# A change to a kernel

A Trainium2 kernel in Tile for eight cores. Each change is traced through the code before it is run; then its result is given, and at the end why.

## The inputs

From the reference program:

~~~python
kernel_name = 'mk_macaron_d1_jaxref_r4_d84acc'
~~~

The reference program's inputs, by name, type and shape, before any split over the cores:

~~~text
L0_attn_u: bfloat16 [2, 2048, 512]
L0_attn_W_in: bfloat16 [1160, 512]
L0_attn_conv_w: bfloat16 [640, 1, 4]
L0_attn_conv_b: bfloat16 [640]
L0_attn_W_out: bfloat16 [512, 512]
L0_attn_A_log: bfloat16 [8]
L0_attn_D_param: bfloat16 [8]
L0_attn_dt_bias: bfloat16 [8]
L0_ffn_W_up: bfloat16 [2048, 512]
L0_ffn_W_gate: bfloat16 [2048, 512]
L0_ffn_W_down: bfloat16 [512, 2048]
~~~

## The kernel

This version passes the check below.

~~~python
from contextlib import ExitStack
import ml_dtypes
import numpy as np
import concourse.bass as bass
from concourse import mybir
from concourse.libnrt import PhysicalAddress, get_dma_mask_from_physical, logical_to_physical_core_id
F32 = mybir.dt.float32
BF = mybir.dt.bfloat16
HF = mybir.dt.float16
ALU = mybir.AluOpType
ACTF = mybir.ActivationFunctionType
AX = mybir.AxisListType
GROUP = [list(range(8))]
LN_EPS = 1e-5
Q_EPS = 1e-8
def input_shard_spec():
    eight = ("core_a", "core_b", "hbm")
    return {
        "L0_attn_u": (None, eight, None),
        "L0_ffn_W_up": (eight, None),
        "L0_ffn_W_gate": (eight, None),
        "L0_attn_W_in": (eight, None),
        "L0_attn_W_out": (eight, None),
    }
def _tables():
    bf = ml_dtypes.bfloat16
    k, m = np.meshgrid(np.arange(128), np.arange(128), indexing="ij")
    triu = (k <= m).astype(np.float32)
    tril = (k > m).astype(np.float32)
    ones = np.ones((128, 128), np.float32)
    dupb = (k == m % 64).astype(np.float32)
    dupc = (k == 64 + m % 64).astype(np.float32)
    c16 = np.concatenate([tril, triu, ones], axis=1).astype(np.float16)
    cbf = np.concatenate([triu, dupb, dupc], axis=1).astype(bf)
    trep = np.repeat(triu[:, :, None], 16, axis=2).reshape(128, 2048).astype(np.float16)
    hot = np.zeros((16, 2, 4, 128), np.float32)
    for blk in range(2):
        for q in range(4):
            for h in range(2):
                hot[blk * 8 + 2 * q + h, blk, q, h * 64:h * 64 + 64] = 1.0
    hot = hot.reshape(16, 1024).astype(bf)
    per_core = np.zeros((8, 80), np.float32)
    for r in range(8):
        if r > 0:
            per_core[r, r - 1] = 1.0
        for s in range(8):
            per_core[r, 72 + s] = 0.0 if s < r else -1e30
            for u in range(8):
                per_core[r, 8 + s * 8 + u] = 1.0 if s < u < r else 0.0
    return c16, cbf, trep, hot, per_core
def kernel(tc, ins, outs):
    nc = tc.nc
    out = outs[0]
    c16_np, cbf_np, trep_np, hot_np, core_np = _tables()
    c16_d = nc.inline_tensor(c16_np, name="c16_table")
    cbf_d = nc.inline_tensor(cbf_np, name="cbf_table")
    trep_d = nc.inline_tensor(trep_np, name="trep_table")
    hot_d = nc.inline_tensor(hot_np, name="hot_table")
    core_d = nc.inline_tensor(core_np, name="core_table")
    def after(late, early):
        tc.add_manual_dep(late.ins, early.ins.name,
                          mybir.DependencyInfo(mybir.DependencyClass.Sync, mybir.DependencyReason.DATA), reason="order")
    def bc(ap, shape):
        return ap.to_broadcast(shape)
    es = ExitStack()
    with es:
        sb = es.enter_context(tc.sbuf_pool(name="persist", bufs=1))
        wk = es.enter_context(tc.sbuf_pool(name="work", bufs=3))
        w1 = es.enter_context(tc.sbuf_pool(name="work1", bufs=1))
        wk3 = es.enter_context(tc.sbuf_pool(name="work3", bufs=3))
        es.enter_context(tc.manual_schedule(engines={mybir.EngineType.PE, mybir.EngineType.Activation, mybir.EngineType.DVE, mybir.EngineType.Pool}))
        pu = es.enter_context(tc.psum_pool(name="pu", bufs=3))
        pm = es.enter_context(tc.psum_pool(name="pm", bufs=3))
        py = es.enter_context(tc.psum_pool(name="py", bufs=2))
        wu = sb.tile([128, 2, 512], BF, name="wu")
        wg = sb.tile([128, 2, 512], BF, name="wg")
        wd = sb.tile([128, 4, 8, 32], BF, name="wd")
        x0 = [sb.tile([128, 2, 512], BF, name=f"x0_{b}") for b in range(2)]
        idb_t = sb.tile([128, 128], BF, name="idb")
        idb = idb_t[:]
        u_in = ins["L0_attn_u"]
        nc.sync.dma_start(out=wu[:], in_=ins["L0_ffn_W_up"][:, :].rearrange("(t p) d -> p t d", p=128))
        nc.gpsimd.memset(idb, 0.0)
        nc.gpsimd.affine_select(out=idb, in_=idb, compare_op=ALU.not_equal, fill=1.0, base=0, pattern=[[-1, 128]], channel_multiplier=1)
        nc.sync.dma_start(out=wg[:], in_=ins["L0_ffn_W_gate"][:, :].rearrange("(t p) d -> p t d", p=128))
        nc.sync.dma_start(out=x0[0][:], in_=u_in[0].rearrange("(t p) d -> p t d", p=128))
        nc.sync.dma_start(out=x0[1][:], in_=u_in[1].rearrange("(t p) d -> p t d", p=128))
        w_in = ins["L0_attn_W_in"]
        wi = w1.tile([128, 2, 512], BF, name="wi", tag="AR")
        wo = w1.tile([64, 512], BF, name="wo", tag="Ed")
        nc.sync.dma_start(out=wi[:, 0, :], in_=w_in[0:128, :])
        nc.sync.dma_start(out=wi[0:18, 1, :], in_=w_in[127:145, :])
        nc.sync.dma_start(out=wo[:], in_=ins["L0_attn_W_out"][:, :])
        pid = nc.sync.partition_id()
        wd_v = ins["L0_ffn_W_down"][:, :].rearrange("(k p) (c j i) -> j k p c i", p=128, j=8, i=32)[bass.ds(pid, 1)]
        for k in range(4):
            nc.sync.dma_start(out=wd[:, k], in_=wd_v[:, k].rearrange("o p c i -> (o p) c i"))
        neg_half = sb.tile([128, 1], F32, name="neg_half")
        nc.gpsimd.memset(neg_half[:], -0.5)
        mean32 = sb.tile([128, 128], F32, name="mean32")
        nc.gpsimd.memset(mean32[:], 2.0 ** -21)
        onesr = sb.tile([1, 256], BF, name="onesr")
        nc.gpsimd.memset(onesr[:], 1.0)
        SBS = [[sb.tile([128, 4, 128], BF, name=f"SBS{b}{c}") for c in range(2)] for b in range(2)]
        for t in SBS[0] + SBS[1]:
            nc.gpsimd.memset(t[:], 0.0)
        part = sb.tile([128, 2, 3], F32, name="part")
        part2 = sb.tile([128, 3], F32, name="part2")
        nc.vector.memset(part[:, :, 2], Q_EPS * 2.0 ** 10)
        nc.vector.memset(part2[:, 2:3], Q_EPS * 2.0 ** 10)
        warm = sb.tile([128, 1], F32, name="warm")
        nc.scalar.activation(out=warm[:], in_=neg_half[:], func=ACTF.Silu)
        mm = nc.tensor.matmul
        def ln_stats(src, ti):
            st = wk3.tile([128, 6], F32, name="ln_st")
            mv = wk3.tile([128, 2], F32, name="ln_mv")
            rs = wk3.tile([128, 1], F32, name="ln_rs")
            nc.vector.bn_stats(st[:], src[:, ti, :])
            nc.vector.bn_aggr(mv[:], st[:])
            nc.vector.tensor_scalar(out=rs[:], in0=mv[:, 1:2], scalar1=LN_EPS, scalar2=None, op0=ALU.add)
            nc.gpsimd.tensor_tensor(out=rs[:], in0=rs[:], in1=neg_half[:], op=ALU.pow)
            return mv, rs
        def ln_norm(src, ti, stats):
            mv, rs = stats
            xn = wk3.tile([128, 512], BF, name="ln_xn")
            nc.vector.tensor_scalar(out=xn[:], in0=src[:, ti, :], scalar1=mv[:, 0:1], scalar2=rs[:],
                                    op0=ALU.subtract, op1=ALU.mult)
            return xn
        def ln_T(xn, ti, xnT):
            ps = pm.tile([128, 4, 128], BF, name="ps_m")
            for k in range(4):
                nc.tensor.transpose(ps[:, k, :], xn[:, k * 128:(k + 1) * 128], idb)
            nc.scalar.copy(out=xnT[:, :, ti * 128:(ti + 1) * 128], in_=ps[:])
        def ln_both(src):
            stats = [ln_stats(src, ti) for ti in range(2)]
            return [ln_norm(src, ti, stats[ti]) for ti in range(2)]
        W = [sb.tile([128, 8, 32, 8], BF, name=f"W{j}") for j in range(8)]
        DT = [sb.tile([128, 8, 512], BF, name=f"DT{a}") for a in range(2)]
        scl = sb.tile([128, 2], F32, name="scl")
        cout = sb.tile([128, 1], F32, name="cout")
        class Ffn:
            def __init__(self, xT, res, dst, hook=None, mid=None):
                self.xT, self.res, self.dst, self.hook, self.mid = xT, res, dst, hook, mid
                self.h = wk.tile([128, 16, 256], BF, name="h")
                self.todo = [(self.up, i) for i in range(16)] + [(self.down, i) for i in range(8)]
                self.pending = []
            def up(self, i):
                j, a = i // 2, i % 2
                ps = pu.tile([128, 2, 256], F32, name="ps_u")
                for g in range(2):
                    for k in range(4):
                        mm(ps[:, g, :], lhsT=W[j][:].rearrange("p r i m -> p (r i) m")[:, 128 * a:128 * a + 128, 4 * g + k],
                           rhs=self.xT[:, k, :], start=(k == 0), stop=(k == 3))
                def epi():
                    sl = wk3.tile([128, 256], BF, name="sl")
                    nc.scalar.activation(out=sl[:], in_=ps[:, 0, :], func=ACTF.Silu, scale=scl[:, 0:1])
                    nc.vector.tensor_tensor(out=self.h[:, i, :], in0=sl[:], in1=ps[:, 1, :], op=ALU.mult)
                return epi
            def down(self, i):
                ti, part4 = i // 4, i % 4
                if part4 == 0:
                    self.ps = pu.tile([128, 512], F32, name="ps_u")
                ps = self.ps
                for n in range(4 * part4, 4 * part4 + 4):
                    a, j = n // 8, n % 8
                    mm(ps[:], lhsT=self.h[:, 2 * j + a, ti * 128:(ti + 1) * 128], rhs=DT[a][:, j, :], start=(n == 0), stop=(n == 15))
                if part4 < 3:
                    return self.mid if i == 5 else None
                def epi():
                    nc.vector.scalar_tensor_tensor(out=self.dst[:, ti, :], in0=ps[:], scalar=cout[:], in1=self.res[:, ti, :],
                                                   op0=ALU.mult, op1=ALU.add)
                    if self.hook:
                        self.hook(ti)
                return epi
            def flush(self):
                while self.pending:
                    self.pending.pop(0)()
            def fill(self, n, hold=False):
                for _ in range(n):
                    if not self.todo:
                        break
                    f, i = self.todo.pop(0)
                    if f == self.down and i == 0:
                        self.flush()
                    new = f(i)
                    if not hold:
                        self.flush()
                    if new:
                        self.pending.append(new)
        wiS = sb.tile([128, 145, 4], BF, name="wiS")
        woS = sb.tile([128, 4, 64], BF, name="woS")
        WI = sb.tile([128, 8, 145, 4], BF, name="WI")
        WO = sb.tile([128, 8, 4, 64], BF, name="WO")
        WIv = WI[:].rearrange("p r i k -> p (r i) k")
        cwb = sb.tile([128, 5, 4], BF, name="cwb")
        cbr = sb.tile([1, 896], BF, name="cbr")
        hv = sb.tile([128, 3, 8], BF, name="hv")
        core = sb.tile([128, 80], F32, name="core")
        c16 = sb.tile([128, 384], HF, name="c16")
        cbf = sb.tile([128, 384], BF, name="cbf")
        trep = sb.tile([128, 128, 16], HF, name="trep")
        hot = sb.tile([16, 2, 4, 128], BF, name="hot")
        conv_b = ins["L0_attn_conv_b"]
        def row(ap):
            return ap.rearrange("(o f) -> o f", o=1)
        early = [
            (cwb[:], ins["L0_attn_conv_w"][:, :, :].rearrange("(f p) o j -> p f (o j)", p=128)),
            (hv[:, 0, :], ins["L0_attn_A_log"][:].partition_broadcast(128)),
            (hv[:, 1, :], ins["L0_attn_dt_bias"][:].partition_broadcast(128)),
            (hv[:, 2, :], ins["L0_attn_D_param"][:].partition_broadcast(128)),
            (cbf[:], cbf_d[:, :]),
        ]
        recp = sb.tile([128, 8, 6], F32, name="recp")
        recp2 = sb.tile([128, 8, 3], F32, name="recp2")
        thr = sb.tile([128, 2], F32, name="thr")
        sd = sb.tile([128, 1], F32, name="sd")
        junk = w1.tile([128, 1024], BF, name="junk", tag="Mm")
        for w, g, cut in ((wu, 0, 384), (wg, 1, 464)):
            flat = w[:].rearrange("p t d -> p (t d)")
            nc.vector.tensor_reduce(out=part[:, g, 0:1], in_=flat[:, 0:cut], axis=AX.X, op=ALU.add, apply_absolute_value=True)
            nc.scalar.activation(out=junk[:, cut:1024], in_=flat[:, cut:1024], func=ACTF.Abs, accum_out=part[:, g, 1:2])
        xnT = [sb.tile([128, 4, 256], BF, name=f"xnT{b}") for b in range(2)]
        qt = [sb.tile([128, 32, 8], BF, name=f"q{j}") for j in range(8)]
        qd = [sb.tile([128, 512], BF, name=f"qd{a}") for a in range(2)]
        x1 = [sb.tile([128, 2, 512], F32, name=f"x1_{b}") for b in range(2)]
        x2 = x1
        x3 = [sb.tile([128, 2, 512], BF, name=f"x3_{b}") for b in range(2)]
        x1stats = {}
        def hook1(b):
            def f(ti):
                x1stats[b, ti] = ln_stats(x1[b], ti)
            def mid():
                ln_T(ln_norm(x1[b], 0, x1stats[b, 0]), 0, xmTs[b])
            return f, mid
        F10 = Ffn(xnT[0], x0[0], x1[0], *hook1(0))
        def warm_up(n):
            ps = pu.tile([128, 512], F32, name="ps_u")
            for _ in range(n):
                mm(ps[:], lhsT=idb, rhs=wu[:, 0, :], start=True, stop=True)
        shared = [recp[:], recp2[:], WI[:], WO[:]] + [t[:] for t in W] + [t[:] for t in DT]
        pw = [py.tile([128, 8, 4, 32], BF, name="ps_y") for _ in range(2)]
        for w, p in ((wu, pw[0]), (wg, pw[1])):
            for t in range(2):
                for k in range(4):
                    nc.tensor.transpose(p[:, 4 * t:4 * t + 4, k, :], w[:, t, k * 128:(k + 1) * 128], idb)
        with tc.collective(replica_groups=GROUP, shared_outs=shared, sems=14) as cc:
            sems = list(cc.sems)
            def gather(dst, src, sem, pattern):
                n = cc.remote_dma_broadcast_einops(dst, src, remote_sem=sems[sem], repeat=pattern)
                cc.wait_inc(sems[sem], n, acquire=[dst])
            gather(recp[:], part[:].rearrange("p g k -> p (g k)"), 0, "R p f -> S p R f")
            stats0 = [ln_stats(x0[0], 0)]
            pwS = [w1.tile([128, 8, 4, 32], BF, name="pwS", tag=("rec", "snd_")[g]) for g in range(2)]
            def to_sbuf(t):
                for g in range(2):
                    nc.scalar.copy(out=pwS[g][:, 4 * t:4 * t + 4], in_=pw[g][:, 4 * t:4 * t + 4])
            to_sbuf(0)
            lsum = sb.tile([128, 4], F32, name="lsum")
            nc.scalar.activation(out=junk[:, 0:512], in_=x0[0][:, 1, :], func=ACTF.Identity, accum_out=lsum[:, 0:1])
            nc.gpsimd.tensor_scalar(out=lsum[:, 1:2], in0=lsum[:, 0:1], scalar1=-1.0 / 512, scalar2=None, op0=ALU.mult)
            nc.scalar.activation(out=junk[:, 0:512], in_=x0[0][:, 1, :], func=ACTF.Square, bias=lsum[:, 1:2], accum_out=lsum[:, 2:3])
            nc.gpsimd.tensor_scalar(out=lsum[:, 3:4], in0=lsum[:, 2:3], scalar1=1.0 / 512, scalar2=LN_EPS, op0=ALU.mult, op1=ALU.add)
            nc.gpsimd.tensor_tensor(out=lsum[:, 3:4], in0=lsum[:, 3:4], in1=neg_half[:], op=ALU.pow)
            to_sbuf(1)
            warm_up(2)
            ps0 = pm.tile([128, 48], F32, name="ps_m")
            mm(ps0[:], lhsT=mean32[:], rhs=recp[:].rearrange("p r k -> p (r k)"), start=True, stop=True)
            warm_up(4)
            nc.vector.tensor_reduce(out=thr[:], in_=ps0[:].rearrange("p (r g k) -> p g r k", r=8, k=3), axis=AX.XY, op=ALU.add)
            below = {}
            def below_of(j0, j1):
                for g in range(2):
                    a = w1.tile([128, j1 - j0, 4, 32], BF, name="qa", tag=("Ch", "xw")[g])
                    nc.vector.tensor_scalar(out=a[:], in0=pwS[g][:, j0:j1], scalar1=thr[:, g:g + 1], scalar2=0.0, op0=ALU.add, op1=ALU.is_lt)
                    for j in range(j0, j1):
                        below[g, j] = a[:, j - j0]
            def piece(j):
                for g in range(2):
                    last = nc.vector.scalar_tensor_tensor(out=qt[j][:, :, 4 * g:4 * g + 4].rearrange("p i k -> p k i"), in0=pwS[g][:, j],
                                                          scalar=thr[:, g:g + 1], in1=below[g, j], op0=ALU.is_gt, op1=ALU.subtract)
                gather(W[j][:], qt[j][:], 1 + j, "R p i m -> S p R i m")
                return last
            below_of(0, 1)
            piece(0)
            xn = [ln_norm(x0[0], 0, stats0[0])]
            ln_T(xn[0], 0, xnT[0])
            xn.append(wk3.tile([128, 512], BF, name="ln_xn"))
            nc.vector.tensor_scalar(out=xn[1][:], in0=x0[0][:, 1, :], scalar1=lsum[:, 1:2], scalar2=lsum[:, 3:4], op0=ALU.add, op1=ALU.mult)
            ln_T(xn[1], 1, xnT[0])
            ps = pm.tile([128, 4, 146], BF, name="ps_m")
            for k in range(4):
                nc.tensor.transpose(ps[:, k, 0:128], wi[:, 0, k * 128:(k + 1) * 128], idb)
                nc.tensor.transpose(ps[:, k, 128:146], wi[0:18, 1, k * 128:(k + 1) * 128], idb[0:18, 0:18])
            nc.scalar.copy(out=wiS[:, 0:128, :], in_=ps[:, :, 0:128].rearrange("p k i -> p i k"))
            nc.scalar.copy(out=wiS[:, 128:145, :], in_=ps[:, :, 129:146].rearrange("p k i -> p i k"))
            ps = pm.tile([128, 4, 64], BF, name="ps_m")
            for k in range(4):
                nc.tensor.transpose(ps[:, k, :], wo[:, k * 128:(k + 1) * 128], idb[0:64, 0:64])
            nc.scalar.copy(out=woS[:], in_=ps[:])
            below_of(1, 2)
            piece(1)
            nc.vector.tensor_scalar(out=scl[:], in0=thr[:], scalar1=2.0, scalar2=None, op0=ALU.mult)
            below_of(2, 4)
            piece(2)
            F10.fill(1)
            piece(3)
            below_of(4, 8)
            F10.fill(1)
            piece(4)
            F10.fill(1)
            wd_flat = wd[:].rearrange("p k c i -> p (k c i)")
            piece(5)
            F10.fill(1)
            nc.scalar.activation(out=junk[:, 0:512], in_=wd_flat[:, 0:512], func=ACTF.Abs, accum_out=part2[:, 0:1])
            F10.fill(1)
            nc.scalar.activation(out=junk[:, 512:1024], in_=wd_flat[:, 512:1024], func=ACTF.Abs, accum_out=part2[:, 1:2])
            gather(recp2[:], part2[:], 9, "R p f -> S p R f")
            piece(6)
            F10.fill(1)
            q7_done = piece(7)
            for dst, src in early:
                after(nc.sync.dma_start(out=dst, in_=src), q7_done)
            F10.fill(2)
            ps0 = pm.tile([128, 24], F32, name="ps_m")
            mm(ps0[:], lhsT=mean32[:], rhs=recp2[:].rearrange("p r k -> p (r k)"), start=True, stop=True)
            pwd = py.tile([128, 2, 512], BF, name="ps_y")
            for a in range(2):
                for k in range(4):
                    nc.tensor.transpose(pwd[:, a, k * 128:(k + 1) * 128], wd[:, k, 4 * a:4 * a + 4, :].rearrange("p c i -> p (c i)"), idb)
            nc.vector.tensor_reduce(out=sd[:], in_=ps0[:], axis=AX.X, op=ALU.add)
            nc.vector.tensor_tensor(out=cout[:], in0=scl[:, 1:2], in1=sd[:], op=ALU.mult)
            F10.fill(1)
            t = []
            for a in range(2):
                t.append(w1.tile([128, 512], BF, name="qa4", tag=("Ch", "xw")[a]))
                nc.vector.tensor_scalar(out=t[a][:], in0=pwd[:, a, :], scalar1=sd[:], scalar2=0.0, op0=ALU.add, op1=ALU.is_lt)
            for a in range(2):
                last_q = nc.vector.scalar_tensor_tensor(out=qd[a][:], in0=pwd[:, a, :], scalar=sd[:], in1=t[a][:],
                                                        op0=ALU.is_gt, op1=ALU.subtract)
                gather(DT[a][:], qd[a][:], 10 + a, "R p d -> S p R d")
                F10.fill(1)
            gather(WI[:], wiS[:], 12, "R p i k -> S p R i k")
            gather(WO[:], woS[:], 13, "R p f d -> S p R f d")
        F10.fill(1)
        stats0 = [ln_stats(x0[1], ti) for ti in range(2)]
        F10.fill(2)
        late = [
            (cbr[:, 0:512], row(conv_b[0:512])),
            (cbr[:, 640:704], row(conv_b[512:576])),
            (cbr[:, 704:768], row(conv_b[512:576])),
            (cbr[:, 768:832], row(conv_b[576:640])),
            (cbr[:, 832:896], row(conv_b[576:640])),
            (core[:], core_d[bass.ds(pid, 1), :].rearrange("o k -> (o k)").partition_broadcast(128)),
            (c16[:], c16_d[:, :]),
            (trep[:], trep_d[:, :].rearrange("p (t c) -> p t c", c=16)),
            (hot[:], hot_d[:, :].rearrange("p (b q m) -> p b q m", b=2, q=4)),
        ]
        for dst, src in late:
            after(nc.sync.dma_start(out=dst, in_=src), last_q)
        triub, dupb, dupc = (cbf[:, i * 128:(i + 1) * 128] for i in range(3))
        tril16, triu16, ones16 = (c16[:, i * 128:(i + 1) * 128] for i in range(3))
        A2 = sb.tile([128, 2, 8], F32, name="A2")
        dtb = sb.tile([128, 2, 8], F32, name="dtb")
        dg = sb.tile([128, 16, 128], BF, name="dg")
        dgB = sb.tile([128, 4, 128], BF, name="dgB")
        dgC = sb.tile([128, 4, 128], BF, name="dgC")
        Dcol = sb.tile([128, 4], BF, name="Dcol")
        cwf = cwb[:].rearrange("p f j -> p (f j)")
        for i in range(0, 16, 4):
            nc.gpsimd.tensor_tensor(out=dg[:, i:i + 4, :], in0=bc(idb.unsqueeze(1), [128, 4, 128]),
                                    in1=bc(cwf[:, i:i + 4].unsqueeze(2), [128, 4, 128]), op=ALU.mult)
        nc.gpsimd.tensor_tensor(out=dgB[:], in0=bc(dupb.unsqueeze(1), [128, 4, 128]),
                                in1=bc(cwf[:, 16:20].unsqueeze(2), [128, 4, 128]), op=ALU.mult)
        nc.gpsimd.tensor_tensor(out=dgC[:], in0=bc(dupc.unsqueeze(1), [128, 4, 128]),
                                in1=bc(cwf[:, 16:20].unsqueeze(2), [128, 4, 128]), op=ALU.mult)
        F10.fill(1)
        xn = [ln_norm(x0[1], ti, stats0[ti]) for ti in range(2)]
        F10.fill(2)
        cbc = sb.tile([128, 6], F32, name="cbc")
        halves = [(hh, slice(hh * 64, hh * 64 + 64)) for hh in range(2)]
        xmTs = [w1.tile([128, 4, 256], BF, name=f"xmT{b}") for b in range(2)]
        F10.fill(2)
        for ti in range(2):
            ln_T(xn[ti], ti, xnT[1])
        F10.fill(24)
        F10.flush()
        for hh, hs in halves:
            nc.vector.tensor_copy(out=Dcol[hs, :], in_=hv[hs, 2, :].rearrange("p (q h) -> p h q", h=2)[:, hh])
        for c in range(2):
            nc.scalar.activation(out=A2[:, c, :], in_=hv[:, 0, :], func=ACTF.Exp)
            nc.vector.tensor_copy(out=dtb[:, c, :], in_=hv[:, 1, :])
        nc.vector.tensor_scalar(out=A2[:], in0=A2[:], scalar1=-1.0, scalar2=None, op0=ALU.mult)
        def mixer(b, ffn, stats, lead):
            fill = ffn.fill
            xmT = xmTs[b]
            lead()
            fill(2)
            xn = ln_norm(x1[b], 1, stats[b, 1])
            fill(2)
            ln_T(xn, 1, xmT)
            fill(1)
            psd = pm.tile([128, 2, 8], F32, name="ps_m")
            for ti in range(2):
                for k in range(4):
                    mm(psd[:, ti, :], lhsT=xmT[:, k, ti * 128:(ti + 1) * 128], rhs=WIv[:, 1152:1160, k], start=(k == 0), stop=(k == 3))
            dt = w1.tile([128, 2, 8], F32, name="dt")
            nc.vector.tensor_tensor(out=dt[:], in0=psd[:], in1=dtb[:], op=ALU.add)
            nc.scalar.activation(out=dt[:], in_=dt[:], func=ACTF.Softplus)
            av = w1.tile([128, 16], F32, name="av")
            nc.vector.tensor_tensor(out=av[:], in0=dt[:].rearrange("p c h -> p (c h)"),
                                    in1=A2[:].rearrange("p c h -> p (c h)"), op=ALU.mult)
            ah = w1.tile([128, 16], HF, name="ah")
            nc.vector.tensor_scalar(out=ah[:], in0=av[:], scalar1=-30000.0, scalar2=None, op0=ALU.max)
            xr = w1.tile([128, 5, 260], BF, name="xr")
            AR = w1.tile([128, 128, 16], HF, name="AR", tag="AR")
            def proj(f):
                ps = pm.tile([128, 256], F32, name="ps_m")
                for k in range(4):
                    mm(ps[:], lhsT=WIv[:, 512 + 128 * f:640 + 128 * f, k], rhs=xmT[:, k, :], start=(k == 0), stop=(k == 3))
                nc.scalar.copy(out=xr[:, f, 3:259], in_=ps[:])
            for f in (4, 0, 1, 2):
                proj(f)
            psc = pm.tile([128, 56], F32, name="ps_m")
            a0, a1 = ah[:, 0:8], ah[:, 8:16]
            mm(psc[:, 0:16].rearrange("p (r h) -> p r h", r=2), lhsT=tril16, rhs=bc(a0.unsqueeze(1), [128, 2, 8]), start=True, stop=False)
            mm(psc[:, 16:24], lhsT=tril16, rhs=a1, start=False, stop=False)
            mm(psc[:, 24:40], lhsT=triu16, rhs=ah[:], start=False, stop=False)
            mm(psc[:, 40:56].rearrange("p (r h) -> p r h", r=2), lhsT=ones16, rhs=bc(a0.unsqueeze(1), [128, 2, 8]), start=False, stop=False)
            mm(psc[:, 0:8], lhsT=ones16, rhs=a1, start=False, stop=False)
            mm(psc[:, 40:48], lhsT=ones16, rhs=a1, start=False, stop=True)
            snd1 = w1.tile([128, 24], BF, name="snd1")
            nc.vector.memset(snd1[:, 15:16], 0.0)
            e0 = w1.tile([128, 4], BF, name="e0")
            l0 = w1.tile([128, 4], F32, name="l0")
            for hh, hs in halves:
                nc.vector.tensor_copy(out=snd1[hs, 16:24].bitcast(F32), in_=psc[hs, 40:48].rearrange("p (q h) -> p h q", h=2)[:, hh])
                nc.vector.tensor_copy(out=l0[hs], in_=psc[hs, 48:56].rearrange("p (q h) -> p h q", h=2)[:, hh])
            for c in range(2):
                cs = slice(8 * c, 8 * c + 8)
                nc.vector.tensor_tensor(out=AR[:, :, cs], in0=trep[:, :, cs], in1=bc(ah[:, cs].unsqueeze(1), [128, 128, 8]), op=ALU.mult)
            proj(3)
            w3 = w1.tile([128, 3, 8], F32, name="w3")
            ecs = w1.tile([128, 16], BF, name="ecs")
            nc.scalar.activation(out=w3[:].rearrange("p c h -> p (c h)"), in_=psc[:, 0:24], func=ACTF.Exp)
            nc.scalar.activation(out=ecs[:], in_=psc[:, 24:40], func=ACTF.Exp)
            nc.scalar.activation(out=e0[:], in_=l0[:], func=ACTF.Exp)
            nc.vector.tensor_copy(out=snd1[:, 0:15].rearrange("p (f j) -> p f j", f=5), in_=xr[:, :, 256:259])
            rec1 = w1.tile([128, 8, 24], BF, name="rec1")
            with tc.collective(replica_groups=GROUP, shared_outs=[rec1[:]], sems=1) as cc:
                n = cc.remote_dma_broadcast_einops(rec1[:], snd1[:], remote_sem=cc.sems[0], repeat="R p f -> S p R f")
                cc.wait_inc(cc.sems[0], n, acquire=[rec1[:]])
            nc.vector.tensor_tensor(out=w3[:, 0:2], in0=w3[:, 0:2], in1=bc(dt[:, 0:1, :], [128, 2, 8]), op=ALU.mult)
            nc.vector.tensor_tensor(out=w3[:, 2:3], in0=w3[:, 2:3], in1=dt[:, 1:2, :], op=ALU.mult)
            sz = w1.tile([128, 4, 256], BF, name="sz")
            psz = []
            for i in range(2):
                ps = pm.tile([128, 2, 256], F32, name="ps_m")
                for f in range(2):
                    for k in range(4):
                        mm(ps[:, f, :], lhsT=WIv[:, 256 * i + 128 * f:256 * i + 128 * f + 128, k], rhs=xmT[:, k, :], start=(k == 0), stop=(k == 3))
                nc.scalar.copy(out=sz[:, 2 * i:2 * i + 2, :], in_=ps[:])
            pse = pm.tile([16, 128], BF, name="ps_m")
            nc.tensor.transpose(pse[:], ecs[:], idb)
            ecT = w1.tile([16, 128], BF, name="ecT")
            nc.vector.tensor_copy(out=ecT[:], in_=pse[:])
            hm = w1.tile([128, 15, 8], F32, name="hm")
            nc.vector.tensor_tensor(out=hm[:], in0=rec1[:, :, 0:15].rearrange("p r f -> p f r"),
                                    in1=bc(core[:, 0:8].unsqueeze(1), [128, 15, 8]), op=ALU.mult)
            hs3 = w1.tile([128, 15], F32, name="hs3")
            nc.vector.tensor_reduce(out=hs3[:], in_=hm[:], axis=AX.X, op=ALU.add)
            nc.vector.tensor_copy(out=xr[:, :, 0:3], in_=hs3[:].rearrange("p (f j) -> p f j", f=5))
            Ed = w1.tile([128, 2, 8, 128], BF, name="Ed")
            fill(1, hold=True)
            for g in range(4):
                if g == 2:
                    fill(1, hold=True)
                ps = pm.tile([128, 4, 128], F32, name="ps_m")
                mm(ps[:], lhsT=tril16, rhs=AR[:, :, 4 * g:4 * g + 4].rearrange("p t c -> p c t"), start=True, stop=True)
                nc.scalar.activation(out=Ed[:, g // 2, (g % 2) * 4:(g % 2) * 4 + 4, :], in_=ps[:], func=ACTF.Exp)
            lT = rec1[:].rearrange("p s f -> p (s f)").bitcast(F32).rearrange("p (s f) -> p s f", s=8)[:, :, 8:12]
            tw = w1.tile([128, 8, 4, 8], F32, name="tw")
            nc.vector.tensor_tensor(out=tw[:], in0=bc(core[:, 8:72].rearrange("p (s u) -> p s u", s=8).unsqueeze(2), [128, 8, 4, 8]),
                                    in1=bc(lT.rearrange("p u q -> p q u").unsqueeze(1), [128, 8, 4, 8]), op=ALU.mult)
            lw = w1.tile([128, 8, 4], F32, name="lw")
            nc.vector.tensor_reduce(out=lw[:], in_=tw[:], axis=AX.X, op=ALU.add)
            nc.vector.tensor_tensor(out=lw[:], in0=lw[:], in1=bc(core[:, 72:80].unsqueeze(2), [128, 8, 4]), op=ALU.add)
            lwb = w1.tile([128, 8, 4], BF, name="lwb")
            nc.scalar.activation(out=lwb[:], in_=lw[:], func=ACTF.Exp)
            xf = w1.tile([128, 4, 256], BF, name="xf")
            xt = w1.tile([128, 2, 512], BF, name="xt")
            xv = xt[:].rearrange("p c (h d) -> p c h d", d=64)
            Bt = w1.tile([128, 2, 128], BF, name="Bt")
            bcf = w1.tile([128, 2, 256], BF, name="bcf")
            xw = w1.tile([128, 3, 512], BF, name="xw")
            xdt = w1.tile([128, 2, 8, 64], BF, name="xdt")
            def weigh(i, c):
                nc.vector.tensor_tensor(out=xw[:, i].rearrange("p (h d) -> p h d", d=64), in0=xv[:, c],
                                        in1=bc(w3[:, i, :].unsqueeze(2), [128, 8, 64]), op=ALU.mult)
            for pair in range(3):
                ps = pm.tile([128, 2, 256], F32, name="ps_m")
                for i in range(2):
                    for j in range(4):
                        tap = dg[:, 4 * (2 * pair + i) + j, :] if pair < 2 else (dgB, dgC)[i][:, j, :]
                        mm(ps[:, i, :], lhsT=tap, rhs=xr[:, min(2 * pair + i, 4), j:j + 256], start=(j == 0), stop=(j == 3))
                for i in range(2):
                    f = 2 * pair + i
                    nc.scalar.activation(out=xf[:, f, :] if pair < 2 else bcf[:, i, :], in_=ps[:, i, :], func=ACTF.Silu, bias=cbc[:, f:f + 1])
                if pair == 1:
                    ffn.flush()
            Cd = bcf[:, 1, :]
            fill(1)
            for c in range(2):
                ps = pm.tile([128, 512], BF, name="ps_m")
                for f in range(4):
                    nc.tensor.transpose(ps[:, f * 128:(f + 1) * 128], xf[:, f, c * 128:(c + 1) * 128], idb)
                nc.scalar.copy(out=xt[:, c, :], in_=ps[:])
                weigh(2 * c, c)
                nc.gpsimd.tensor_tensor(out=xdt[:, c], in0=xv[:, c], in1=bc(dt[:, c, :].unsqueeze(2), [128, 8, 64]), op=ALU.mult)
            ps = pm.tile([128, 2, 128], BF, name="ps_m")
            for c in range(2):
                nc.tensor.transpose(ps[:, c, :], bcf[:, 0, c * 128:(c + 1) * 128], idb)
            nc.scalar.copy(out=Bt[:], in_=ps[:])
            xD = w1.tile([128, 4, 256], BF, name="xD")
            nc.gpsimd.tensor_tensor(out=xD[:], in0=xf[:], in1=bc(Dcol[:].unsqueeze(2), [128, 4, 256]), op=ALU.mult)
            fill(1)
            snd = w1.tile([128, 64, 4], BF, name="snd")
            ps = pm.tile([128, 512], F32, name="ps_m")
            mm(ps[:], lhsT=Bt[:, 0, :], rhs=xw[:, 0, :], start=True, stop=False)
            mm(ps[:], lhsT=Bt[:, 1, :], rhs=xw[:, 2, :], start=False, stop=True)
            psv = ps[:].rearrange("p (q h d) -> p h d q", h=2, d=64)
            nc.vector.tensor_copy(out=snd[0:64], in_=psv[0:64, 0])
            nc.scalar.copy(out=snd[64:128], in_=psv[64:128, 1])
            nc.scalar.activation(out=sz[:], in_=sz[:], func=ACTF.Silu)
            rec = w1.tile([128, 8, 256], BF, name="rec")
            with tc.collective(replica_groups=GROUP, shared_outs=[rec[:]], sems=1) as cc:
                n = cc.remote_dma_broadcast_einops(rec[:], snd[:].rearrange("p d q -> p (d q)"), remote_sem=cc.sems[0],
                                                   repeat="R p f -> S p R f")
                cc.wait_inc(cc.sems[0], n, acquire=[rec[:]])
            weigh(1, 0)
            Gm = w1.tile([128, 2, 128], BF, name="Gm")
            Mm = w1.tile([128, 2, 8, 128], BF, name="Mm")
            ps = pm.tile([128, 2, 128], F32, name="ps_m")
            for c in range(2):
                cslc = slice(c * 128, c * 128 + 128)
                mm(ps[:, c, :], lhsT=bcf[0:64, 0, cslc], rhs=bcf[0:64, 1, cslc], start=True, stop=True)
            nc.vector.tensor_tensor(out=Gm[:], in0=ps[:], in1=bc(triub.unsqueeze(1), [128, 2, 128]), op=ALU.mult)
            fill(1)
            ps = pm.tile([128, 512], F32, name="ps_m")
            mm(ps[:], lhsT=Bt[:, 0, :], rhs=xw[:, 1, :], start=True, stop=True)
            P1 = w1.tile([128, 64, 4], F32, name="P1")
            psv = ps[:].rearrange("p (q h d) -> p h d q", h=2, d=64)
            for hh, hs in halves:
                nc.scalar.copy(out=P1[hs], in_=psv[hs, hh])
            for c in range(2):
                nc.vector.tensor_tensor(out=Mm[:, c], in0=Ed[:, c], in1=bc(Gm[:, c, :].unsqueeze(1), [128, 8, 128]), op=ALU.mult)
            fill(1)
            Ch = w1.tile([128, 2, 4, 128], BF, name="Ch")
            for c in range(2):
                ps = pm.tile([128, 4, 128], F32, name="ps_m")
                for q in range(4):
                    mm(ps[:, q, :], lhsT=hot[:, c, q, :], rhs=ecT[:], start=True, stop=True)
                nc.vector.tensor_tensor(out=Ch[:, c], in0=ps[:],
                                        in1=bc(Cd[:, c * 128:c * 128 + 128].unsqueeze(1), [128, 4, 128]), op=ALU.mult)
            fill(1)
            yq = []
            for i in range(2):
                ps = py.tile([128, 2, 256], F32, name="ps_y")
                for qq in range(2):
                    q = 2 * i + qq
                    for c in range(2):
                        for hh, hs in halves:
                            mm(ps[hs, qq, c * 128:(c + 1) * 128], lhsT=xdt[:, c, 2 * q + hh, :], rhs=Mm[:, c, 2 * q + hh, :],
                               start=(qq == 0 and c == 0), stop=False)
                yq.append(ps)
                fill(1)
            ts = w1.tile([128, 8, 64, 4], BF, name="ts", tag="Mm")
            nc.vector.tensor_tensor(out=ts[:], in0=rec[:].rearrange("p s (d q) -> p s d q", q=4),
                                    in1=bc(lwb[:].unsqueeze(2), [128, 8, 64, 4]), op=ALU.mult)
            t4 = w1.tile([128, 4, 64, 4], BF, name="t4", tag="xw")
            nc.vector.tensor_tensor(out=t4[:], in0=ts[:, 0:4], in1=ts[:, 4:8], op=ALU.add)
            fill(1)
            t2 = w1.tile([128, 2, 64, 4], BF, name="t2")
            nc.vector.tensor_tensor(out=t2[:], in0=t4[:, 0:2], in1=t4[:, 2:4], op=ALU.add)
            Si = w1.tile([128, 64, 4], BF, name="Si")
            nc.vector.tensor_tensor(out=Si[:], in0=t2[:, 0], in1=t2[:, 1], op=ALU.add)
            S1 = w1.tile([128, 64, 4], BF, name="S1")
            nc.vector.tensor_tensor(out=S1[:], in0=Si[:], in1=bc(e0[:].unsqueeze(1), [128, 64, 4]), op=ALU.mult)
            for hh, hs in halves:
                nc.scalar.copy(out=SBS[b][0][hs, :, hh * 64:hh * 64 + 64], in_=Si[hs].rearrange("p d q -> p q d"))
                nc.vector.tensor_tensor(out=SBS[b][1][hs, :, hh * 64:hh * 64 + 64], in0=S1[hs].rearrange("p d q -> p q d"),
                                        in1=P1[hs].rearrange("p d q -> p q d"), op=ALU.add)
            fill(2)
            yg = w1.tile([128, 4, 256], BF, name="yg")
            for i in range(2):
                for qq in range(2):
                    q = 2 * i + qq
                    for c in range(2):
                        mm(yq[i][:, qq, c * 128:(c + 1) * 128], lhsT=SBS[b][c][:, q, :], rhs=Ch[:, c, q, :],
                           start=False, stop=(qq == 1 and c == 1))
                nc.vector.tensor_tensor(out=yg[:, 2 * i:2 * i + 2, :], in0=yq[i][:], in1=xD[:, 2 * i:2 * i + 2, :], op=ALU.add)
                nc.vector.tensor_tensor(out=yg[:, 2 * i:2 * i + 2, :], in0=yg[:, 2 * i:2 * i + 2, :], in1=sz[:, 2 * i:2 * i + 2, :], op=ALU.mult)
            fill(1)
            x2stats, xn = [], []
            for ti in range(2):
                ps = pu.tile([128, 512], F32, name="ps_u")
                for f in range(4):
                    mm(ps[:], lhsT=yg[:, f, ti * 128:(ti + 1) * 128], rhs=WO[:, :, f, :], start=(f == 0), stop=(f == 3))
                nc.vector.tensor_tensor(out=x2[b][:, ti, :], in0=ps[:], in1=x1[b][:, ti, :], op=ALU.add)
                if ti == 1:
                    xn.append(ln_norm(x2[b], 0, x2stats[0]))
                x2stats.append(ln_stats(x2[b], ti))
                fill(1)
            ln_T(xn[0], 0, xfT[b])
            fill(1)
            xn.append(ln_norm(x2[b], 1, x2stats[1]))
            fill(1)
            ln_T(xn[1], 1, xfT[b])
        def emit_out(b, ti):
            ev = wk.tile([128, 8, 512], BF, name="ev", tag="h")
            with tc.collective(replica_groups=GROUP, shared_outs=[ev[:]], sems=1) as cc:
                n = cc.remote_dma_broadcast_einops(ev[:], x3[b][:, ti, :], remote_sem=cc.sems[0], repeat="R p f -> S p R f")
                cc.wait_inc(cc.sems[0], n, acquire=[ev[:]])
            nc.sync.dma_start(out=out[b].rearrange("(r t p) d -> t p r d", r=8, t=2)[ti], in_=ev[:])
        xfT = [sb.tile([128, 4, 256], BF, name=f"xfT{b}") for b in range(2)]
        F11 = Ffn(xnT[1], x0[1], x1[1], *hook1(1))
        def lead0():
            ps = pm.tile([128, 6], F32, name="ps_m")
            for i, col in enumerate((0, 128, 256, 384, 640, 768)):
                mm(ps[:, i:i + 1], lhsT=cbr[:, col:col + 128], rhs=onesr[:, 0:1], start=True, stop=True)
            nc.vector.tensor_copy(out=cbc[:], in_=ps[:])
        mixer(0, F11, x1stats, lead0)
        F11.fill(24)
        F11.flush()
        F20 = Ffn(xfT[0], x2[0], x3[0], lambda ti: emit_out(0, ti))
        mixer(1, F20, x1stats, lambda: None)
        F20.fill(24)
        F20.flush()
        class LastFfn(Ffn):
            def down(self, i):
                ti, half, part2 = i // 4, (i // 2) % 2, i % 2
                cs = slice(half * 256, half * 256 + 256)
                if part2 == 0:
                    self.ps = pu.tile([128, 256], F32, name="ps_u")
                ps = self.ps
                for n in range(8 * part2, 8 * part2 + 8):
                    a, j = n // 8, n % 8
                    mm(ps[:], lhsT=self.h[:, 2 * j + a, ti * 128:(ti + 1) * 128], rhs=DT[a][:, j, cs], start=(n == 0), stop=(n == 15))
                if part2 == 0:
                    return None
                def epi():
                    nc.vector.scalar_tensor_tensor(out=self.dst[:, ti, cs], in0=ps[:], scalar=cout[:], in1=self.res[:, ti, cs],
                                                   op0=ALU.mult, op1=ALU.add)
                    self.hook(ti, half)
                return epi
        evs = {}
        def to_rank0(ti, half):
            cs = slice(half * 256, half * 256 + 256)
            ev = evs[ti]
            dst = ev[:, :, cs]
            sem = cc.sems[2 * ti + half]
            for arm in tc.SwitchCoreId([mybir.EngineType.Pool], n=512):
                rank = arm.logical % 8
                first = arm.logical - rank
                def phys(r):
                    return logical_to_physical_core_id(first + r, arm.node_id_4)
                to = PhysicalAddress.from_phys(phys(0), node_id=arm.node_id_4)
                cc.remote_dma(ev[:, rank, cs], x3[1][:, ti, cs], remote_sem=sem, pid=to.pnc, routing_id=to.rid,
                              dma_engine_mask=get_dma_mask_from_physical(arm.pa.phys, to.phys))
                if rank == 0:
                    n = sum(bin(get_dma_mask_from_physical(phys(r), to.phys)).count("1") for r in range(8))
                    cc.wait_inc(sem, n, acquire=[dst])
            nc.sync.dma_start(out=out[1].rearrange("(r t p) d -> t p r d", r=8, t=2)[ti][:, :, cs], in_=dst)
        F21 = LastFfn(xfT[1], x2[1], x3[1], to_rank0)
        F21.fill(8)
        for ti in range(2):
            evs[ti] = wk.tile([128, 8, 512], BF, name="ev", tag="h")
            nc.gpsimd.memset(evs[ti][:], 0.0)
        F21.fill(8)
        with tc.collective(replica_groups=GROUP, shared_outs=[evs[0][:], evs[1][:]], sems=4) as cc:
            F21.fill(24)
            F21.flush()
~~~

## The check

Each version is built for the chip and then run in the instruction-level simulator with its race detector on. The run must end, and the outputs must be finite and agree with the reference within bounds. A version can fail by a data race, a semaphore race, a deadlock, NaN or inf, wrong values, a read of memory that it has not written, or a refusal by the build. The simulator fills memory that was never written with NaN and refuses most reads of bytes that still belong to an earlier tile. Tile gives a tile its slot at its first write; tiles of one tag take their slots in the order in which the code first writes them, while other ready work may be reordered; a deadlock over slots is found when the kernel is built.

## Change 1, to the kernel above

~~~diff
--- before.py
+++ after.py
@@ -393,12 +393,33 @@
         def mixer(b, ffn, stats, lead):
             fill = ffn.fill
             xmT = xmTs[b]
+            xr = w1.tile([128, 5, 260], BF, name="xr")
+            AR = w1.tile([128, 128, 16], HF, name="AR", tag="AR")
+            psz = [py.tile([128, 2, 256], F32, name="ps_y") for _ in range(2)]
+            sz = w1.tile([128, 4, 256], BF, name="sz")
+            def proj_x(ti):
+                ps = pm.tile([128, 4, 128], F32, name="ps_m")
+                for f in range(4):
+                    for k in range(4):
+                        mm(ps[:, f, :], lhsT=WIv[:, 512 + 128 * f:640 + 128 * f, k], rhs=xmT[:, k, ti * 128:ti * 128 + 128],
+                           start=(k == 0), stop=(k == 3))
+                return ps
+            def proj_z(ti):
+                for f in range(4):
+                    for k in range(4):
+                        mm(psz[f // 2][:, f % 2, ti * 128:ti * 128 + 128], lhsT=WIv[:, 128 * f:128 * f + 128, k],
+                           rhs=xmT[:, k, ti * 128:ti * 128 + 128], start=(k == 0), stop=(k == 3))
             lead()
-            fill(2)
+            fill(1)
             xn = ln_norm(x1[b], 1, stats[b, 1])
-            fill(2)
+            ps = proj_x(0)
+            nc.scalar.copy(out=xr[:, 0:4, 3:131], in_=ps[:])
+            ffn.flush()
+            nc.scalar.activation(out=warm[:], in_=neg_half[:], func=ACTF.Softplus)
+            proj_z(0)
+            fill(1, hold=True)
             ln_T(xn, 1, xmT)
-            fill(1)
+            fill(1, hold=True)
             psd = pm.tile([128, 2, 8], F32, name="ps_m")
             for ti in range(2):
                 for k in range(4):
@@ -406,20 +427,22 @@
             dt = w1.tile([128, 2, 8], F32, name="dt")
             nc.vector.tensor_tensor(out=dt[:], in0=psd[:], in1=dtb[:], op=ALU.add)
             nc.scalar.activation(out=dt[:], in_=dt[:], func=ACTF.Softplus)
+            nc.scalar.activation(out=warm[:], in_=neg_half[:], func=ACTF.Exp)
+            ps = pm.tile([128, 256], F32, name="ps_m")
+            for k in range(4):
+                mm(ps[:], lhsT=WIv[:, 1024:1152, k], rhs=xmT[:, k, :], start=(k == 0), stop=(k == 3))
+            nc.vector.tensor_copy(out=xr[:, 4, 3:259], in_=ps[:])
             av = w1.tile([128, 16], F32, name="av")
             nc.vector.tensor_tensor(out=av[:], in0=dt[:].rearrange("p c h -> p (c h)"),
                                     in1=A2[:].rearrange("p c h -> p (c h)"), op=ALU.mult)
             ah = w1.tile([128, 16], HF, name="ah")
             nc.vector.tensor_scalar(out=ah[:], in0=av[:], scalar1=-30000.0, scalar2=None, op0=ALU.max)
-            xr = w1.tile([128, 5, 260], BF, name="xr")
-            AR = w1.tile([128, 128, 16], HF, name="AR", tag="AR")
-            def proj(f):
-                ps = pm.tile([128, 256], F32, name="ps_m")
-                for k in range(4):
-                    mm(ps[:], lhsT=WIv[:, 512 + 128 * f:640 + 128 * f, k], rhs=xmT[:, k, :], start=(k == 0), stop=(k == 3))
-                nc.scalar.copy(out=xr[:, f, 3:259], in_=ps[:])
-            for f in (4, 0, 1, 2):
-                proj(f)
+            def decays(c):
+                cs = slice(8 * c, 8 * c + 8)
+                nc.vector.tensor_tensor(out=AR[:, :, cs], in0=trep[:, :, cs], in1=bc(ah[:, cs].unsqueeze(1), [128, 128, 8]), op=ALU.mult)
+            decays(0)
+            ps = proj_x(1)
+            nc.vector.tensor_copy(out=xr[:, 0:4, 131:259], in_=ps[:])
             psc = pm.tile([128, 56], F32, name="ps_m")
             a0, a1 = ah[:, 0:8], ah[:, 8:16]
             mm(psc[:, 0:16].rearrange("p (r h) -> p r h", r=2), lhsT=tril16, rhs=bc(a0.unsqueeze(1), [128, 2, 8]), start=True, stop=False)
@@ -435,10 +458,6 @@
             for hh, hs in halves:
                 nc.vector.tensor_copy(out=snd1[hs, 16:24].bitcast(F32), in_=psc[hs, 40:48].rearrange("p (q h) -> p h q", h=2)[:, hh])
                 nc.vector.tensor_copy(out=l0[hs], in_=psc[hs, 48:56].rearrange("p (q h) -> p h q", h=2)[:, hh])
-            for c in range(2):
-                cs = slice(8 * c, 8 * c + 8)
-                nc.vector.tensor_tensor(out=AR[:, :, cs], in0=trep[:, :, cs], in1=bc(ah[:, cs].unsqueeze(1), [128, 128, 8]), op=ALU.mult)
-            proj(3)
             w3 = w1.tile([128, 3, 8], F32, name="w3")
             ecs = w1.tile([128, 16], BF, name="ecs")
             nc.scalar.activation(out=w3[:].rearrange("p c h -> p (c h)"), in_=psc[:, 0:24], func=ACTF.Exp)
@@ -449,16 +468,9 @@
             with tc.collective(replica_groups=GROUP, shared_outs=[rec1[:]], sems=1) as cc:
                 n = cc.remote_dma_broadcast_einops(rec1[:], snd1[:], remote_sem=cc.sems[0], repeat="R p f -> S p R f")
                 cc.wait_inc(cc.sems[0], n, acquire=[rec1[:]])
+            decays(1)
             nc.vector.tensor_tensor(out=w3[:, 0:2], in0=w3[:, 0:2], in1=bc(dt[:, 0:1, :], [128, 2, 8]), op=ALU.mult)
             nc.vector.tensor_tensor(out=w3[:, 2:3], in0=w3[:, 2:3], in1=dt[:, 1:2, :], op=ALU.mult)
-            sz = w1.tile([128, 4, 256], BF, name="sz")
-            psz = []
-            for i in range(2):
-                ps = pm.tile([128, 2, 256], F32, name="ps_m")
-                for f in range(2):
-                    for k in range(4):
-                        mm(ps[:, f, :], lhsT=WIv[:, 256 * i + 128 * f:256 * i + 128 * f + 128, k], rhs=xmT[:, k, :], start=(k == 0), stop=(k == 3))
-                nc.scalar.copy(out=sz[:, 2 * i:2 * i + 2, :], in_=ps[:])
             pse = pm.tile([16, 128], BF, name="ps_m")
             nc.tensor.transpose(pse[:], ecs[:], idb)
             ecT = w1.tile([16, 128], BF, name="ecT")
@@ -508,6 +520,7 @@
                 if pair == 1:
                     ffn.flush()
             Cd = bcf[:, 1, :]
+            proj_z(1)
             fill(1)
             for c in range(2):
                 ps = pm.tile([128, 512], BF, name="ps_m")
@@ -520,6 +533,8 @@
             for c in range(2):
                 nc.tensor.transpose(ps[:, c, :], bcf[:, 0, c * 128:(c + 1) * 128], idb)
             nc.scalar.copy(out=Bt[:], in_=ps[:])
+            for i in range(2):
+                nc.scalar.activation(out=sz[:, 2 * i:2 * i + 2, :], in_=psz[i][:], func=ACTF.Silu)
             xD = w1.tile([128, 4, 256], BF, name="xD")
             nc.gpsimd.tensor_tensor(out=xD[:], in0=xf[:], in1=bc(Dcol[:].unsqueeze(2), [128, 4, 256]), op=ALU.mult)
             fill(1)
@@ -530,7 +545,6 @@
             psv = ps[:].rearrange("p (q h d) -> p h d q", h=2, d=64)
             nc.vector.tensor_copy(out=snd[0:64], in_=psv[0:64, 0])
             nc.scalar.copy(out=snd[64:128], in_=psv[64:128, 1])
-            nc.scalar.activation(out=sz[:], in_=sz[:], func=ACTF.Silu)
             rec = w1.tile([128, 8, 256], BF, name="rec")
             with tc.collective(replica_groups=GROUP, shared_outs=[rec[:]], sems=1) as cc:
                 n = cc.remote_dma_broadcast_einops(rec[:], snd[:].rearrange("p d q -> p (d q)"), remote_sem=cc.sems[0],
@@ -599,7 +613,7 @@
                            start=False, stop=(qq == 1 and c == 1))
                 nc.vector.tensor_tensor(out=yg[:, 2 * i:2 * i + 2, :], in0=yq[i][:], in1=xD[:, 2 * i:2 * i + 2, :], op=ALU.add)
                 nc.vector.tensor_tensor(out=yg[:, 2 * i:2 * i + 2, :], in0=yg[:, 2 * i:2 * i + 2, :], in1=sz[:, 2 * i:2 * i + 2, :], op=ALU.mult)
-            fill(1)
+            fill(2)
             x2stats, xn = [], []
             for ti in range(2):
                 ps = pu.tile([128, 512], F32, name="ps_u")
@@ -611,9 +625,8 @@
                 x2stats.append(ln_stats(x2[b], ti))
                 fill(1)
             ln_T(xn[0], 0, xfT[b])
-            fill(1)
             xn.append(ln_norm(x2[b], 1, x2stats[1]))
-            fill(1)
+            fill(3)
             ln_T(xn[1], 1, xfT[b])
         def emit_out(b, ti):
             ev = wk.tile([128, 8, 512], BF, name="ev", tag="h")
~~~

### Trace

1. The hunks, in diff order.
 - Mixer head: `xr`, `AR`, `sz` and two `psz` tiles (pool `py`, name `ps_y`, 2 slots) are created early. `proj_x(ti)` (a `ps_m` tile) and `proj_z(ti)` (writes `psz`) are defined. `fill(2)`, `fill(2)`, `fill(1)` become `fill(1)`, `ffn.flush()`, `fill(1, hold=True)`, `fill(1, hold=True)`. These touch `ps_u` (3 slots). A Softplus into `warm` is added.
 - After `dt`: an Exp into `warm`, a projection of feature 4 into `xr[:, 4, 3:259]`, `decays(0)`, then `proj_x(1)` into `xr[:, 0:4, 131:259]`. The old `proj` goes.
 - The loop writing both halves of `AR`, and `proj(3)`, are removed. `decays(1)` comes after the first collective.
 - The old z projection through `ps_m` is removed. `proj_z(1)` comes after the conv pairs. Silu reads `psz` into `sz`, and the old in-place Silu goes.
 - Tail fills: one `fill(1)` becomes `fill(2)`, and `fill(1)`, `fill(1)` become one `fill(3)`.

2. Does `proj_x(0)` read `xmT[:, k, 0:128]` before anything writes it? `mid()` runs `ln_T(ln_norm(x1[b], 0, ...), 0, xmTs[b])`. `down` returns `self.mid` at `i == 5`, and it is popped at the flush of `i == 6`. Its statistics come from the epilogue of `i == 3`, popped at `i == 4`. `F10.fill(24)` and `F10.flush()` stand before `mixer(0, ...)`, and `F11.fill(24)` and `F11.flush()` before `mixer(1, ...)`. Columns 0:128 are therefore written in both mixers, while 128:256 are written by `ln_T(xn, 1, xmT)` before `psd`, feature 4 and `proj_x(1)` read them.

3. Coverage of `xr`. Features 0 to 3 get columns 3:131 from the ACT copy and 131:259 from the DVE copy; feature 4 gets 3:259. `snd1` reads 256:259 of all five after those writes. Columns 0:3 come from `hs3` as before. The conv reads `j:j + 256`, at most 3:259. Nothing that is read is left unwritten.

4. Can the split groups in one `psz` bank lose partial sums? Each tile is 2 × 256 × 4 = 2048 bytes, one bank. In `proj_z(0)`, f=0 runs k=0..3 to its end, then f=1 starts and clears the bits. The Trainium skill's PSUM page says that a start clears bits and leaves the data of bytes the matmul does not write. `proj_z(1)` later overwrites only columns 128:256 of each half, and no earlier group is still to be accumulated. The first halves survive until the Silu.

5. Slots of `ps_y`. `psz[0]` and `psz[1]` take both. Their last readers are the two Silu activations into `sz`, issued before `yq` is first written. `proj_z(1)` on PE precedes those in turn and needs no new slot. Mixer 1's `psz` follows the readers of mixer 0's `yq`. No cycle over this tag.

6. `AR`: `decays(0)` writes channels 0:8 and `decays(1)` writes 8:16, both before the `Ed` loop's matmuls with `AR[:, :, 4 * g:4 * g + 4]`. The operands of the new copies are PSUM to SBUF on DVE or ACT, which the Trainium skill's PSUM page permits.

7. Now the `ps_u` tiles, `bufs=3`. `up` allocates one each and its only readers are in `epi`: the ACT Silu of `ps[:, 0, :]` and the DVE multiply of `ps[:, 1, :]`. `fill` calls `new = f(i)`, then `if not hold: self.flush()`, then appends the epilogue. Is the number of held tiles ever above 3? Counting in the old code for a fresh F11:
 - `fill(2)`, `fill(2)`, `fill(1)`: up0 to up4, pending [e4].
 - `fill(1, hold=True)` before the `Ed` loop: up5, pending [e4, e5].
 - `fill(1, hold=True)` at `g == 2`: up6, pending [e4, e5, e6]. Exactly 3 tiles.
 - `ffn.flush()` at `pair == 1` frees them.

8. The same count in the new code.
 - `fill(1)`: up0, pending [e0].
 - `ffn.flush()`: e0 issued, pending [].
 - `fill(1, hold=True)` after `proj_z(0)`: up1, pending [e1].
 - `fill(1, hold=True)` after `ln_T`: up2, pending [e1, e2].
 - The unaltered `fill(1, hold=True)` after `Ed` is created: up3, pending [e1, e2, e3]; up3 can take up0's slot. All 3 slots are held.
 - The unaltered `if g == 2: fill(1, hold=True)`: up4 is a fourth live tile.
 The region between the two hunks is untouched and holds no `flush`, so no epilogue is issued between up1 and up4.

9. Can up4 get a slot? Its first matmul must wait for the release of up1's tile, which needs e1's Silu and multiply. e1 is issued only at the `pair == 1` flush. Could ACT reach it regardless? `tc.manual_schedule(engines={... PE ... Activation ... DVE ... Pool})` names all four, so each queue keeps the code's order. On ACT, before e1 there stand the `Exp` into `Ed` for g=2 and g=3, and the Silus of conv pairs 0 and 1. The `Exp` for g=2 reads `ps` from `mm(ps[:], lhsT=tril16, ...)`, which PE meets after up4's matmuls. So PE waits at up4 for e1 on ACT, and ACT waits at `Exp` g=2 for a matmul behind up4. The cycle closes, on every core and already in mixer 0; F20 in mixer 1 counts the same.

10. Remaining places. The two `warm` activations write a tile which nothing reads, from the written `neg_half`, on ACT alone. In the tail, `fill(2)` and `fill(3)` are not held, so each leaves one pending epilogue. By then a `ps_u` for `WO` makes at most three live tiles together with one pending and one new. Leftover work is taken by `F11.fill(24)`.

11. Weighing. The data paths in steps 2 to 6 close. The fault is the fourth held `ps_u` tile over three slots, independent of timing as long as ACT and PE keep program order. A slot cycle of this sort is found when the kernel is built, before any simulation. The only doubt is whether ACT could issue e1 ahead of `Exp` g=2, which the manual schedule speaks against. The forecast is a deadlock over `ps_u`.

Verdict before the run: it deadlocks (chance of passing: 7 in 100).

### Result

The version deadlocked.

~~~text
concourse.bass_interp.DeadlockException: Deadlock detected!
Tile ps_u_879 (needed by I-880, InstMatmult from kernel.py::152) is waiting for a slot of tag 'ps_u' (without tag= or offset=, a tile's tag is its name) of pool 'pu' (bufs=3); all of that tag's slots are held by ps_u_759, ps_u_774, ps_u_864.
If the tiles on a line above must be live at the same time, raise bufs= for their tag or give some of them another tag.
Core 0, ins I-881, InstMatmult from kernel.py::152 deadlocked waiting for instruction I-880, InstMatmult from kernel.py::152 to start in instruction I-881
Core 0, ins I-882, InstMatmult from kernel.py::152 deadlocked waiting for instruction I-881, InstMatmult from kernel.py::152 to start in instruction I-882
Core 0, ins I-887, InstMatmult from kernel.py::152 deadlocked waiting for instruction I-886, InstMatmult from kernels/tile_own_5
~~~

## Trying a fix

Steps 8 and 9 hold: ps_u_879, first written by I-880, is likely up4's tile; ps_u_759, ps_u_774, ps_u_864 are likely those of up1 to up3, filling bufs=3. The message's end is cut. At most three held fills may precede the `pair == 1` flush; the fourth must follow it.

~~~diff
--- before.py
+++ after.py
@@ -485,6 +485,4 @@
             fill(1, hold=True)
             for g in range(4):
-                if g == 2:
-                    fill(1, hold=True)
                 ps = pm.tile([128, 4, 128], F32, name="ps_m")
                 mm(ps[:], lhsT=tril16, rhs=AR[:, :, 4 * g:4 * g + 4].rearrange("p t c -> p c t"), start=True, stop=True)
@@ -522,5 +520,5 @@
             Cd = bcf[:, 1, :]
             proj_z(1)
-            fill(1)
+            fill(2)
             for c in range(2):
                 ps = pm.tile([128, 512], BF, name="ps_m")
~~~

Only up1, up2 and up3 now stay pending until the flush at `pair == 1`: three tiles for three slots. `fill(2)` then starts up4 and up5, issuing e4 after up5's matmuls. The mixer's total remains 22, so the tail still ends at down5 and the hooks keep their places. The split `psz` groups and the `ps_m` order count clean; what remains is a race or value fault that the deadlock hid. Chance of passing: 88 in 100.

The patched version passed the check.

The run confirms that three held fills fit and that the deadlock hid no second fault under this check; the patched version was not run on a chip. The patch cures the fault: no fourth tile is claimed before the `pair == 1` flush. That the fourth held fill "must follow" that flush is stricter than needed: it must not stand ahead of a matmul for which ACT or DVE waits before it reaches e1. It gives up the PE filler work at `g == 2`, which moves behind the conv pairs and `proj_z(1)`. The rest of the change stays, and no other place needs mending.

## Why change 1 failed

A held fill claims a slot of its tag and defers the only readers that could release one. Once the pending epilogues fill `bufs`, the next tile's first matmul holds PE until e1 has run. That alone is only a wait. It is a deadlock here because ACT, in code order, must pass the `Exp` for g=2 before e1, and the matmul which that `Exp` reads stands behind up4 on PE. The deferral comes from `fill`, where `hold=True` skips `flush()`. Before the change the unheld calls at the mixer's head left one epilogue pending, which just left room for the two held calls in the unchanged lines.

On a chip. The build stops while the instructions are being ordered, so no program exists and nothing reaches a chip.

The trace in hindsight. Steps 8 and 9 decided it. The run of the change settles the doubt in step 11 about ACT issuing e1 early, and the patched version bears out the count.

Step 10 is false in "each leaves one pending epilogue". Counting the calls up to the tail gives 15 `up` items, so `fill(2)` runs the last `up` and then `down(0)`, which flushes first and returns `None`: nothing is pending. `fill(3)` ends on `down(5)`, which returns `mid`, no epilogue of a tile (and `None` for F20). The bound of three live tiles still holds.

To carry over. When held calls to a deferred-epilogue helper are added, count the tiles pending from one flush to the next, including the old held calls left in unchanged lines, against the tag's `bufs`. Where the count exceeds `bufs` and a manual schedule keeps these queues and the writer's in the code's order, see whether the queues that run the oldest epilogue must first wait for an instruction behind the blocked write; if so, it deadlocks.
